# A change to a kernel

A Trainium2 kernel in raw Bass. Each change is traced through the code before it is run; then its result is given, and at the end why.

## The inputs

From the reference program:

~~~python
kernel_name = 'mk_seq_postln_d2_jaxref_r8_359c28'
~~~

The reference program's inputs, by name, type and shape:

~~~text
L0_attn_x: float32 [4, 512, 256]
L0_attn_Wq: float32 [256, 256]
L0_attn_Wk: float32 [256, 256]
L0_attn_Wv: float32 [256, 256]
L0_attn_Wp: float32 [256, 256]
L0_attn_bp: float32 [256]
L0_ffn_router_w: float32 [256, 8]
L0_ffn_router_b: float32 [8]
L0_ffn_expert_w: float32 [8, 256, 256]
L0_ffn_expert_b: float32 [8, 256]
L0_ffn_out_w: float32 [256, 256]
L0_ffn_out_b: float32 [256]
L1_attn_w_q: float32 [256, 2048]
L1_attn_w_kv: float32 [256, 1024]
L1_attn_w_dense: float32 [2048, 256]
L1_ffn_router_w: float32 [8, 256]
L1_ffn_w1: float32 [1024, 256]
L1_ffn_b1: float32 [1024]
L1_ffn_w2: float32 [256, 1024]
L1_ffn_b2: float32 [256]
~~~

## The kernel

This version passes the check below. Parts that the changes do not touch are left out, as marked.

~~~python
from contextlib import ExitStack
import concourse.bass as bass
from concourse import mybir
F32 = mybir.dt.float32
BF16 = mybir.dt.bfloat16
ALU = mybir.AluOpType
ACT = mybir.ActivationFunctionType
AX = mybir.AxisListType
P = 128
E = 256
KE = E // P
NB = 4
TOK = 512
TT = TOK // P
NT = NB * TT
HEADS = 16
D0 = E // HEADS
D1 = 128
NH = NB * HEADS
VC = D0 + 1
NX = 8
# ... lines 22 to 25 left out
CH = 1024
NCH = 19
# ... lines 28 to 31 left out
S_OFF = {1: 0, 0: 256, 2: 384, 3: 768}
S_COLS = 1280
# ... lines 34 to 50 left out
DVE_X = 5
# ... lines 52 to 81 left out
POOL_HALVES = {slot - 3: half for slot, half in enumerate(
    (n, part) for n in range(NCH) for part in range(2) if part == 1 or n % 2 == 0)}
SPLIT_AT = {n: slot for slot, (n, part) in POOL_HALVES.items() if part == 1}
ACT_HIGH = {SPLIT_AT[n] - 1: n for n in range(1, NCH, 2)}
# ... lines 86 to 98 stand in the diff
    steps = []
    for n in range(NF + AHEAD):
# ... lines 101 to 103 left out
            steps.append(("outputs", n - AHEAD))
    return steps
# ... lines 106 to 112 stand in the diff
    with ctx:
        def sb(name, shape, dt=F32):
# ... lines 115 to 117 left out
        def ds(start, size):
            return slice(start, start + size)
# ... lines 120 to 122 left out
        w_hi = sb("w_hi", [P, NCH * CH + HEADS * NX], BF16)
        w_lo = sb("w_lo", [P, NCH * CH + HEADS * NX], BF16)
        wqkv_hi = sb("wqkv_hi", [P, KE, 3 * E], BF16)
        wqkv_lo = sb("wqkv_lo", [P, KE, 3 * E], BF16)
        scr = sb("scr", [P, 16384])
        att = sb("att", [P, 4 * S_COLS])
# ... lines 129 to 133 left out
        ones_b = sb("ones_b", [P, P], BF16)
# ... lines 135 to 140 left out
        rw_f = sb("rw_f", [P, 2, KE * NX])
        rw_hi = sb("rw_hi", [P, 2, KE * NX], BF16)
        rw_lo = sb("rw_lo", [P, 2, KE * NX], BF16)
# ... lines 144 to 163 left out
        def dense_rows(w):
            return w[:, WD:WD + HEADS * DW].rearrange("p (h c) -> p h c", c=DW)
        def chunk_at(w, n):
            if n in DENSE_CHUNKS:
                first = 4 * (n - DENSE_CHUNKS[0])
                return dense_rows(w)[:, first:first + 4, 0:E]
            return w[:, ds(n * CH + (HEADS * NX if n > DENSE_CHUNKS[-1] else 0), CH)]
        def staged(n):
            part = stage[:, ds((n % 2) * CH, CH)]
            return part.rearrange("p (h c) -> p h c", c=E) if n in DENSE_CHUNKS else part
# ... lines 174 to 180 stand in the diff
        v1_hi, v1_lo = w_hi[:, 2048:3072], w_lo[:, 2048:3072]
        ps_hi = [w_hi[:, 3072:3072 + S_COLS], wqkv_hi[:, :, :].rearrange("p k n -> p (k n)")[:, 0:S_COLS]]
        ps_lo = [w_lo[:, 3072:3072 + S_COLS], wqkv_lo[:, :, :].rearrange("p k n -> p (k n)")[:, 0:S_COLS]]
# ... lines 184 to 200 left out
        future, ident_s, future_s = [scr[:, 7968 + 64 * i:8032 + 64 * i].bitcast(BF16) for i in range(3)]
        mask_b, mask_s = past[:, 0, :], past[:, 1, :]
        v_tok = scr[:, 7168:7424]
        v_pos = [scr[:, 7424 + 272 * i:7696 + 272 * i].rearrange("p (u k d) -> p u k d", u=4, d=VC) for i in range(2)]
        probs = [att[:, 2 * S_COLS * i:2 * S_COLS * (i + 1)] for i in range(2)]
# ... lines 206 to 211 stand in the diff
        def tiles(base, n, width, dt=F32):
            return [scr[:, base + width * i:base + width * (i + 1)].bitcast(dt) if dt != F32
                    else scr[:, base + width * i:base + width * (i + 1)] for i in range(n)]
        rcc = scr[:, 7168:7168 + NH * TT].rearrange("p (u q) -> p u q", q=TT)
# ... lines 216 to 233 left out
        after = s_sb[1][:, 384:1280]
# ... lines 235 to 244 left out
        bank = [ctx.enter_context(nc.psum_tensor(f"bank{i}", [P, 512], F32)) for i in range(8)]
# ... lines 246 to 254 left out
        ch_done = sem("ch_done")
        eb_ready = sem("eb_ready")
# ... lines 257 to 288 left out
        ld_fold = sem("ld_fold")
# ... lines 290 to 298 left out
        def _(sp):
# ... lines 300 to 307 left out
            sp.dma_start(consts[:, P:CONSTS], const_d[:, P:CONSTS]).then_inc(ld_c, 16)
            sp.dma_start(xt_f[:, 1, :], x_t_d[:, 1, :]).then_inc(ld_x[1], 16)
            sp.wait_ge(w_lo_d, KE)
            for cc in range(2):
                sp.dma_start(stage[:, cc * CH:cc * CH + CH], wall_d[:, cc * CH:cc * CH + CH]).then_inc(ld_ch[cc], 16)
            sp.wait_ge(c_ready, C_ALL)
# ... lines 314 to 323 left out
            def load_small(i):
                if i == 0:
                    sp.dma_start(bp_bc[:, :], bp_d.partition_broadcast(P)).then_inc(ld_bp, 16)
                else:
                    sp.dma_start(*small[i - 1]).then_inc(ld_b, 16)
            def load_x(b):
                sp.wait_ge(x_lo_d, x_pieces(b - 1))
                sp.dma_start(xt_f[:, b % 2, :], x_t_d[:, b, :]).then_inc(ld_x[b % 2], 16)
            def load_chunk(cc):
                sp.wait_ge(ch_done, cc - 1)
                sp.dma_start(stage[:, (cc % 2) * CH:(cc % 2) * CH + CH],
                             wall_d[:, cc * CH:cc * CH + CH]).then_inc(ld_ch[cc % 2], 16)
            def v_out(g):
                sp.wait_ge(a["vt"], g + 1)
                sp.dma_start(v_dram[g * P:(g + 1) * P, :], v_tok).then_inc(v_wr, 16)
            def v_back(g):
                hold(sp, a["pv"], 3 * (g - 1))
                sp.wait_ge(v_wr, 16 * (g + 1))
# ... lines 342 to 345 left out
            for p in SLOTS:
# ... lines 347 to 360 left out
                if p == EB_SLOT:
                    sp.wait_ge(eb_ready, 1)
                    sp.wait_ge(a["vp"], NT)
                    for q in range(4):
# ... lines 365 to 370 stand in the diff
                    sp.wait_ge(*ready)
                    sp.dma_start_transpose(dst[u % 2][:, :].rearrange("p (b q) -> p b q", q=P), src[u % 2]
# ... lines 373 to 383 stand in the diff
                sp.dma_start_transpose(
                    chosen_t[:, b * TT * TOK:(b + 1) * TT * TOK].rearrange("p (b q) -> p b q", q=P),
                    chosen[:, b * TT * TOK:(b + 1) * TT * TOK]).then_inc(turned_picks[b], 16)
            for t, n in DEVIATIONS:
                if t < ALONE:
                    sp.wait_ge(e["x"], t + n)
                else:
                    sp.wait_ge(e["xl"], t - ALONE + 1)
                sp.dma_start(out_d[:, t:t + n, :],
                             x_tok[:, t * E:(t + n) * E].rearrange("p (t e) -> p t e", e=E)).then_inc(out_done, 16)
            sp.wait_ge(out_done, 16 * len(DEVIATIONS))
        @block.tensor
        def _(pe):
            def mm3(out, l_hi, l_lo, r_hi, r_lo, start, stop, check=False):
# ... lines 398 to 403 stand in the diff
            def l0_project(g):
                pe.wait_ge(x_lo_d, 1 if g == 0 else x_pieces(g // TT + 1))
                hold(pe, a["plo"], 2 * g)
                hold(pe, a["vc"], g - 3)
                for k, (hi, lo) in enumerate(tokens(g)):
# ... lines 409 to 422 left out
            def l0_stack(g, which):
# ... lines 424 to 440 left out
                last.then_inc(a[("tq", "tk")[which]], 1)
            def l0_scores(p, chunk):
# ... lines 443 to 448 left out
                for i, (qt, col) in enumerate(S_CHUNKS[chunk]):
# ... lines 450 to 459 left out
                    for h in range(2):
                        last = pe.matmul(out[h][:, col:col + w], q_stack[g % 2][half(h), ds(j * TOK + qt * P, P)],
                                         k_stack[g % 3][half(h), ds(j * TOK, w)], start=False, stop=True,
                                         skip_group_check=True)
                        if i == len(S_CHUNKS[chunk]) - 1:
                            last.then_inc(a["s"], 1)
            def l0_row_maxima(p):
# ... lines 467 to 471 left out
                pe.matmul(bank[2][:, :], ident_b[:, :], q_stack[g % 2][:, ds(j * TOK, TOK)], start=True, stop=False,
                          skip_group_check=True)
# ... lines 474 to 477 left out
            def l0_turned_scores(p, chunk):
# ... lines 479 to 482 left out
                for i, (kt, col) in enumerate(K_CHUNKS[chunk]):
# ... lines 484 to 492 left out
                    for h in range(2):
                        last = pe.matmul(out[h][:, col:col + w], k_stack[g % 3][half(h), ds(j * TOK + kt * P, P)],
                                         q_max[p % 2][half(h), kt * P:TOK], start=False, stop=True,
                                         skip_group_check=True)
                        if i == len(K_CHUNKS[chunk]) - 1:
                            last.then_inc(a["st"], 1)
            def l0_context(g, chunk):
# ... lines 500 to 510 left out
                last.then_inc(a["pv"], 1)
            def l0_context_turns(g):
                pe.wait_ge(a["pve"], g + 1)
                for qt in range(TT):
                    last = pe.transpose(bank[6][:, qt * P:(qt + 1) * P], ctx_t[:, qt * P:(qt + 1) * P], ident_f)
                last.then_inc(a["ct"], 1)
# ... lines 517 to 522 stand in the diff
                        l0_turned_scores(p, chunk)
                    if chunk == 0 and j == 0 and 0 <= g - 1 < NT:
                        l0_context(g - 1, 2)
# ... lines 526 to 537 left out
                    for what, t in early(p, chunk):
# ... lines 539 to 545 left out
                        elif what == "first":
                            if t == 0:
                                pe.wait_ge(ch_done, 1)
# ... lines 549 to 573 left out
            def first_project(t):
                pe.wait_ge(m["tlo"], TURNS.index(("cc", t)) + 1)
# ... lines 576 to 584 stand in the diff
                pe.wait_ge(m["r1"], min(TT * (b + 1) + 1, NT))
                for t in range(TT):
                    hi, lo = tb_hi[(TT * b + t) % TB], tb_lo[(TT * b + t) % TB]
                    for k in range(KE):
                        ks = slice(k * NX, (k + 1) * NX)
# ... lines 590 to 593 left out
            def experts(t, p):
# ... lines 595 to 601 left out
                if p == 0:
                    hold(pe, m["ge"], 4 * t)
                    for q in (1, 2, 3, 0):
                        rows = slice(32 * q, 32 * q + 3)
# ... lines 606 to 614 left out
            pe.wait_ge(ch_done, NCH)
            pe.wait_ge(eb_moved, 12 * 16)
            pe.wait_ge(a["vc"], NT)
            def l1_project(which, g, j=0):
# ... lines 619 to 633 left out
                else:
                    for k in range(KE):
                        base = WKV + k * 1024 + (g % 4) * P if which == "k" else WQ + k * 2048 + (g % 4) * TOK + j * P
                        last = mm3(out[:, :], w_hi[:, ds(base, P)], w_lo[:, ds(base, P)],
                                   xt_hi[:, k, ds(tok, TOK)], xt_lo[:, k, ds(tok, TOK)],
                                   k == 0, k == KE - 1)
# ... lines 640 to 645 stand in the diff
                    pe.wait_ge(m["ge"], 4 * NT)
                    l1_project("k", 0)
# ... lines 648 to 693 left out
            def turned_span(pt, kt, q0, n):
                first = S_OFF[q0] // P + kt
                blocks = pt[:, :].rearrange("p (b q) -> p b q", q=P)
                return blocks[:, first:first + 3 * (n - 1) + 1:3, :]
            def l1_pv(g, j):
# ... lines 699 to 704 left out
                for kt, q0, n in L1_SPANS:
                    vs = ds(vb + kt * P, P)
                    out = bank[6][:, q0 * P:(q0 + n) * P].rearrange("p (b q) -> p b q", q=P)
                    hi, lo = turned_span(pt_hi[j % 2], kt, q0, n), turned_span(pt_lo[j % 2], kt, q0, n)
                    pe.matmul(out, v1_hi[:, vs], hi, start=(kt, q0) == (0, 0), stop=False, skip_group_check=True)
# ... lines 710 to 732 stand in the diff
                    cs = ds(cb + hd * TOK, P)
                    ws = slice(WD + hd * DW, WD + (hd + 1) * DW)
                    last = mm3(out, ct_hi[:, cs], ct_lo[:, cs], w_hi[:, ws], w_lo[:, ws], hd == 0, hd == HEADS - 1, True)
                    if hd == 0:
                        for k in range(KE):
                            xs, ks = ds((g - TT) * P, P), slice(k * NX, (k + 1) * NX)
                            mm3(out[:, E:DW], xt_hi[:, k, xs], xt_lo[:, k, xs], router_hi[:, ks], router_lo[:, ks],
                                False, False, True)
                return last
# ... lines 742 to 748 stand in the diff
                if part == 1:
                    last.then_inc(c["o"], 1)
            def last_dense(t, h0, h1):
                if t == DONE + 1 and h0 == 0:
                    pe.wait_ge(c["od"], t)
                    pe.wait_ge(e["lgc"], DONE)
                pe.wait_ge(c["clo"], HEADS * (NB - 1) + h1)
# ... lines 756 to 758 left out
            def add_rows(t):
                pe.matmul(bank[DENSE_BANKS[t % TT]][:, 0:E], ident_f, x_tok[:, t * E:(t + 1) * E], start=False, stop=True,
                          skip_group_check=True).then_inc(e["sum"], 1)
            def l1_group(g, dense):
                for j in range(4):
# ... lines 764 to 771 left out
                    if is_last(g) and j >= 2:
                        if j == 2:
                            pe.wait_ge(c["plo"], NH)
                        last_dense(DONE, 6 * (j - 2), 6 * (j - 1))
                    if behind >= 2:
# ... lines 777 to 787 stand in the diff
                        l1_scores(*((g, j + 1) if j < 3 else (g + 1, 0)), 1)
            pe.wait_ge(m["tlo"], len(TURNS))
# ... lines 790 to 803 left out
            def ranks():
# ... lines 805 to 810 left out
                pe.matmul(rank, ones_b[:, :], half_x.unsqueeze(1).to_broadcast([P, 2, P]), start=True, stop=False,
                          skip_group_check=True)
                pe.matmul(rank, upper_b[:, :], picks[:, :, :], start=False, stop=False, skip_group_check=True)
                pe.wait_ge(e["cntb"], 1)
                pe.matmul(rank[:, 0:P], count_b[:, 0:P], past_b, start=False, stop=False, skip_group_check=True)
# ... lines 816 to 825 stand in the diff
                    pe.wait_ge(e["rlo"], t // TT + 1)
                    if t == 0:
                        pe.wait_ge(e["iotad"], 1)
                cs = slice(t * E + k * P, t * E + (k + 1) * P)
# ... lines 830 to 843 left out
            def outputs(i):
                pe.wait_ge(e["hlo"], i + 1)
                for t in range(TT):
                    ts = slice(t * P, (t + 1) * P)
                    ws = slice(W2 + i * E, W2 + (i + 1) * E)
                    last = mm3(bank[2 + t // 2][:, (t % 2) * E:(t % 2 + 1) * E], h_hi[i % HB][:, ts],
                               h_lo[i % HB][:, ts], w_hi[:, ws], w_lo[:, ws],
# ... lines 851 to 857 stand in the diff
                if t >= 8:
                    if t - 8 in SHARED:
# ... lines 860 to 873 stand in the diff
            l1_pv(NT - 1, 2)
            last_dense(DONE + 1, 0, 13)
            last_dense(DONE + 3, 0, 13)
            l1_pv(NT - 1, 3)
            for t, head in ((DONE, 12), (DONE + 1, 13), (DONE + 2, 12), (DONE + 3, 13)):
                last_dense(t, head, HEADS - 1)
            for t in range(DONE, NT):
                last_dense(t, HEADS - 1, HEADS)
            pe.wait_ge(e["lgc"], NT)
# ... lines 883 to 891 stand in the diff
                    gather(k, t)
            for what, i in ffn_steps():
                if what == "hidden":
# ... lines 895 to 905 stand in the diff
                return act.activation(out, in_, ACT.Copy)
            def w_high(k):
                act.wait_ge(ld_w[k], 16)
                copy(wqkv_hi[:, k, :], wqkv_f[:, k * 3 * E:(k + 1) * 3 * E]).then_inc(w_hi_d, 1)
# ... lines 910 to 917 left out
            def parts(ap):
                return ap.rearrange("p (c d) -> p c d", d=D0)
            def l0_parts_high(g):
                hold(act, a["tk"], g - 1)
                act.wait_ge(a["proj"], g + 1)
                copy(q_tok[g % 2][:, :, Q_HI:Q_HI + D0], parts(bank[6][:, 0:E])).then_inc(a["phi"], 1)
                copy(k_tok[g % 2][:, :, K_HI:K_HI + D0], parts(bank[6][:, E:2 * E])).then_inc(a["phi"], 1)
# ... lines 925 to 929 left out
            def l0_query_maxima(p):
                hold(act, a["st"], 6 * (p - 1))
                act.wait_ge(a["nm"], p + 1)
                copy(q_max[p % 2], bank[2][:, :]).then_inc(a["qt"], 1)
# ... lines 934 to 941 left out
            def l0_context(g):
                act.wait_ge(a["pv"], 3 * g + 3)
                copy(ctx_t, bank[6][:, :]).then_inc(a["pve"], 1)
# ... lines 945 to 947 left out
            def weights_high(n):
                act.wait_ge(ld_ch[n % 2], 16 * (n // 2 + 1))
                copy(chunk_at(w_hi, n), staged(n)).then_inc(ch_hi[n % 2], 1)
# ... lines 951 to 1005 left out
            def l1_high(which, g, j=0):
                half = (g % 2) * TOK
                if which == "q":
                    hold(act, c["s"], 12 * g + 3 * j - 3)
                    hold(act, c["proj"], 4 * g + j + 1)
                    copy(qt_hi[j % 2], bank[4][:, :]).then_inc(c["phi"], 1)
                elif which == "k":
                    hold(act, c["kv"], 2 * g + 1)
                    copy(k1_hi[:, ds(half, TOK)], bank[5][:, :]).then_inc(c["kvh"], 1)
                else:
                    hold(act, c["kv"], 2 * g + 2)
                    copy(v1_hi[:, ds(half, TOK)], bank[5][:, :]).then_inc(c["kvh"], 1)
# ... lines 1018 to 1047 left out
            def l1_context_high(g, j):
# ... lines 1049 to 1051 left out
                copy(ct_hi[:, ds(at, TOK)], bank[6][:, :]).then_inc(c["chi"], 1)
            def l1_group(g):
                for j in range(4):
# ... lines 1055 to 1060 left out
                        l1_high("q", *((g, j + 2) if j < 2 else (g + 1, j - 2)))
                    if behind >= 2:
# ... lines 1063 to 1072 stand in the diff
                copy(row_hi[:, rows], x_tok[:, rows]).then_inc(e["rhi"], 1)
            for g in range(NT):
# ... lines 1075 to 1083 left out
            copy(count_b, bank[5][:, 0:2 * P]).then_inc(e["cntb"], 1)
            act.wait_ge(c["rstd"], DONE + 1)
# ... lines 1086 to 1089 left out
            copy(row_hi[:, DONE * E:NT * E], x_tok[:, DONE * E:NT * E]).then_inc(e["rhi"], 1)
# ... lines 1091 to 1093 left out
            for k in range(KE):
                act.wait_ge(e["buf"], k + 1)
                copy(xt_hi[:, k, 0:TOK], bank[(3, 6)[k]][:, :]).then_inc(e["bhi"], 1)
            for n in range(NF):
# ... lines 1098 to 1101 left out
                copy(h_hi[n % HB], hf[n % HB]).then_inc(e["hhi"], 1)
            for i in range(2):
                act.wait_ge(e["y"], NF + i)
                copy(y_hi[:, 2 * i * E:2 * (i + 1) * E], bank[2 + i][:, :]).then_inc(e["yhi"], 1)
            def share(t):
                i = SHARED.index(t)
                act.wait_ge(e["z"], t + 1)
                act.wait_ge(e["gates"], 1)
                hold(act, e["add"], i - 1)
                act.activation(y_share[i % 2], bank[BACK_BANKS[t % 8]][:, 0:E], ACT.Copy, scale=g1[:, t:t + 1]
                               ).then_inc(e["shr"], 1)
            def norms(t0, n):
                act.wait_ge(e["rstd"], DEVIATIONS.index((t0, n)) + 1)
                for t in range(t0, t0 + n):
# ... lines 1116 to 1128 stand in the diff
            def __init__(self, eng, semaphore, base):
                self.eng, self.sem, self.base, self.n = eng, semaphore, base, 0
            def __call__(self, ins):
                ins.then_inc(self.sem, 1)
                self.n += 1
                hold(self.eng, self.sem, self.base + self.n)
        def router_max(dve, chain, logits, n, lgd):
            w = n * NX
            chain(dve.tensor_reduce(r1c[:, 2, 0:n], logits, AX.X, ALU.max))
            dve.tensor_tensor(rt[:, 0, 0:w].rearrange("p (t x) -> p t x", x=NX), logits,
                              r1c[:, 2, 0:n].unsqueeze(2).to_broadcast([P, n, NX]), ALU.subtract).then_inc(lgd, 1)
# ... lines 1140 to 1164 left out
        def _(dve):
            def low(out, bank_cols, hi):
                return dve.tensor_tensor(out, bank_cols, hi, ALU.subtract)
# ... lines 1168 to 1171 left out
            def w_low(k):
                dve.wait_ge(w_hi_d, k + 1)
                low(wqkv_lo[:, k, :], wqkv_f[:, k * 3 * E:(k + 1) * 3 * E], wqkv_hi[:, k, :]).then_inc(w_lo_d, 1)
# ... lines 1175 to 1180 left out
            def parts(ap):
# ... lines 1182 to 1239 left out
            def turned_low(kind, t):
# ... lines 1241 to 1248 left out
                low(lo, kt(bank[turn_bank(i)][:, 0:E]), hi).then_inc(m["tlo"], 1)
            chain = Chain(dve, m["dve"], 0)
            def context(t):
                b, q = t // TT, t % TT
                if t >= 2:
                    dve.wait_ge(m["tp"], TURNS.index(("cc", t - 2)) + 1)
                dve.tensor_tensor(cc[t % 2].rearrange("p (h d) -> p h d", d=D0),
# ... lines 1256 to 1265 stand in the diff
                    dve.wait_ge(m["xb"], t + 1)
                dve.tensor_tensor(rows, bank[2 if which == 1 else 3][:, 0:E], rows, ALU.add).then_inc(m[f"r{which}"], 1)
                dve.wait_ge(m[f"r{which}"], t + 1)
                chain(dve.bn_stats(stats[:, slot, :], rows))
                dve.bn_aggr(mv[:, slot, :], stats[:, slot, :]).then_inc(m[f"agg{which}"], 1)
            def norm(t, which):
                rows = x_tok[:, t * E:(t + 1) * E]
                slot = 2 * (which - 1) + t % 2
                dve.wait_ge(m[f"rstd{which}"], t + 1)
                dve.tensor_scalar(rows, rows, mv[:, slot, 0:1], rstd[:, slot:slot + 1], ALU.subtract, ALU.mult
                                  ).then_inc(m[f"x{which}"], 1)
            def sums_inverse(half):
                heads = slice(half * NH // 2, (half + 1) * NH // 2)
# ... lines 1279 to 1282 left out
            def route(b):
                dve.wait_ge(m["lg"], b + 1)
                tiles_b = slice(b * TT, (b + 1) * TT)
                dve.tensor_tensor(lg[:, tiles_b, :], bank[2][:, 0:TT * NX].rearrange("p (t x) -> p t x", x=NX),
                                  rb_bc[:, :].unsqueeze(1).to_broadcast([P, TT, NX]), ALU.add).then_inc(m["lgc"], 1)
# ... lines 1288 to 1293 left out
            def gate(b):
# ... lines 1295 to 1300 left out
                dve.tensor_tensor(gates[:, tiles_b, :], row(1), wide(3), ALU.mult).then_inc(m["gates"], 1)
# ... lines 1302 to 1345 left out
            def mix(t, p):
# ... lines 1347 to 1352 left out
                for x in range(2 * p, min(2 * p + 2, DVE_X)):
                    part = ge[p][:, (x % 2) * E:(x % 2 + 1) * E]
# ... lines 1355 to 1427 left out
            def l1_context_low(g, j):
# ... lines 1429 to 1431 left out
                low(ct_lo[:, ds(at, TOK)], bank[6][:, :], ct_hi[:, ds(at, TOK)]).then_inc(c["clo"], 1)
            def l1_join(t):
                rows = x_tok[:, ds(t * E, E)]
                i = 0
                hold(dve, c["o"], t + 1)
                dve.tensor_tensor(rows, bank[7][:, 0:E], rows, ALU.add).then_inc(c["od"], 1)
                dve.tensor_copy(lg[:, t, :], bank[7][:, E:DW]).then_inc(e["lgc"], 1)
                hold(dve, c["od"], t + 2)
                dve.bn_stats(stats[:, i, :], rows).then_inc(c["st"], 1)
                hold(dve, c["st"], t + 1)
                dve.bn_aggr(mv[:, i, :], stats[:, i, :]).then_inc(c["mv"], 1)
            def l1_norm(t):
                rows = x_tok[:, ds(t * E, E)]
# ... lines 1445 to 1463 stand in the diff
                    behind = 4 * g + j if is_first(g) else 2
                    ahead = 3 - j if is_last(g) else 4
# ... lines 1466 to 1475 left out
                        maxima(c, *((g, j + 1) if j < 3 else (g + 1, 0)), 0, D1 ** -0.5)
                    if 0 < g < NT - 1 and j < 2:
# ... lines 1478 to 1487 stand in the diff
            maxima(c, 0, 0, 0, D1 ** -0.5)
            l1_group(0, False)
# ... lines 1490 to 1498 left out
            first, second = [picks[:, k * NT:(k + 1) * NT, :] for k in range(2)]
# ... lines 1500 to 1519 left out
            dve.wait_ge(e["lgc"], DONE)
# ... lines 1521 to 1527 left out
            for t in range(DONE, NT):
                dve.wait_ge(c["o"], t + 1)
                dve.tensor_copy(lg[:, t, :], bank[DENSE_BANKS[t % TT]][:, E:DW]).then_inc(e["lgc"], 1)
# ... lines 1531 to 1533 left out
            for k in range(2):
                ks = slice(k * NT, (k + 1) * NT)
# ... lines 1536 to 1548 left out
            def deviation(t):
                i, rows = t - DONE, bank[DENSE_BANKS[t % TT]][:, 0:E]
                dve.wait_ge(e["sum"], i + 1)
                dve.bn_stats(stats[:, i, :], rows).then_inc(c["st"], 1)
                dve.wait_ge(c["st"], t + 1)
# ... lines 1554 to 1561 stand in the diff
            dve.wait_ge(e["rhi"], NB)
            low(row_lo[:, rows], x_tok[:, rows], row_hi[:, rows]).then_inc(e["rlo"], 1)
            dve.wait_ge(c["rstd"], DONE + 1)
# ... lines 1565 to 1574 left out
            dve.tensor_tensor(g1[:, :], kept[:, 0:NT], r1c[:, 3, :], ALU.mult).then_inc(e["gates"], 1)
            for k in range(KE):
                dve.wait_ge(e["bhi"], k + 1)
                low(xt_lo[:, k, 0:TOK], bank[(3, 6)[k]][:, :], xt_hi[:, k, 0:TOK]).then_inc(e["blo"], 1)
            for n in range(NF):
                dve.wait_ge(e["hhi"], n + 1)
                low(h_lo[n % HB], hf[n % HB], h_hi[n % HB]).then_inc(e["hlo"], 1)
            for i in range(2):
                dve.wait_ge(e["yhi"], i + 1)
                cols = slice(2 * i * E, 2 * (i + 1) * E)
                low(y_lo[:, cols], bank[2 + i][:, :], y_hi[:, cols]).then_inc(e["ylo"], 1)
            def add(t):
                rows = x_tok[:, t * E:(t + 1) * E]
# ... lines 1588 to 1590 left out
                dve.scalar_tensor_tensor(rows, bank[BACK_BANKS[t % 8]][:, 0:E], g1[:, t:t + 1], rows,
                                         ALU.mult, ALU.add).then_inc(e["yr"], 1)
                dve.wait_ge(e["yr"], i)
            def measure(t):
                if t in SHARED:
                    dve.wait_ge(e["add"], SHARED.index(t) + 1)
                chain(dve.bn_stats(stats_t[:, t, :], x_tok[:, t * E:(t + 1) * E]))
                dve.bn_aggr(mv_t[:, t, :], stats_t[:, t, :]).then_inc(e["agg"], 1)
            def last_norm(t):
                rows = x_tok[:, t * E:(t + 1) * E]
                dve.wait_ge(e["rstd"], DEVIATIONS.index((t, 1)) + 1)
# ... lines 1602 to 1611 left out
        def _(pool):
            pool.memset(ones_b[:, :], 1.0).then_inc(c_ready, 1)
# ... lines 1614 to 1649 left out
            def l0_split_maxima(p):
                pool.wait_ge(a["max"], 6 * (p + 1))
                hold(pool, a["nm"], p - 1)
                rest, first = nm_r[:, p % 2, :, :], nm0[:, p % 2, :, :]
# ... lines 1654 to 1659 left out
            def add_bias(i):
# ... lines 1661 to 1664 left out
                rows = x_tok[:, 2 * i * E:2 * (i + 1) * E].rearrange("p (t e) -> p t e", e=E)
# ... lines 1666 to 1711 left out
            def mix(t, p):
# ... lines 1713 to 1717 left out
                for x in range(max(2 * p, DVE_X), 2 * p + 2):
                    share = pc[t % 2] if x == DVE_X else pc_x[x % 2]
# ... lines 1720 to 1734 left out
            def add_out_bias(t):
                rows = x_tok[:, t * E:(t + 1) * E]
# ... lines 1737 to 1753 left out
            def l1_group(g, dense):
                for j in range(4):
# ... lines 1756 to 1758 left out
                    for qt in L1_ORDER:
                        at = slice(S_OFF[qt], S_OFF[qt] + (qt + 1) * P)
                        pool.tensor_scalar(ps_hi[j % 2][:, at], s_sb[j % 2][:, at], rr[:, j % 2, qt:qt + 1], 1.0,
                                           ALU.mult, ALU.mult).then_inc(c["row"], 1)
# ... lines 1763 to 1766 left out
            def rows_low(b):
                rows = slice(b * TT * E, (b + 1) * TT * E)
# ... lines 1769 to 1774 left out
            def gated_bias(t):
                rows = x_tok[:, t * E:(t + 1) * E]
# ... lines 1777 to 1779 left out
                pool.tensor_tensor(rows, rows, b2g[t % 2], ALU.add).then_inc(e["xb"], 1)
# ... lines 1781 to 1784 left out
            def deviations(t0, n):
                ts = slice(t0, t0 + n)
                pool.wait_ge(e["agg"], max(MEASURES.index(t) for t in range(t0, t0 + n)) + 1)
# ... lines 1788 to 1794 left out
            def add_share(t):
                rows, i = x_tok[:, t * E:(t + 1) * E], SHARED.index(t)
                pool.wait_ge(e["xb"], t + 1)
# ... lines 1798 to 1809 stand in the diff
    import numpy as np
    import concourse.bacc as bacc
    from concourse.bass_utils import run_bass_kernel_spmd
    v = {n: np.asarray(x) for n, x in inputs.items()}
    def rows(w):
# ... lines 1815 to 1845 left out
~~~

## The check

Each version is built for the chip and then run in the instruction-level simulator with its race detector on. The run must end, and the outputs must be finite and agree with the reference within bounds. A version can fail by a data race, a semaphore race, a deadlock, NaN or inf, wrong values, a read of memory that it has not written, or a refusal by the build. The simulator fills memory that was never written with NaN and refuses most reads of bytes that still belong to an earlier tile.

## Change 1, to the kernel above

~~~diff
--- before.py
+++ after.py
@@ -86,13 +86,14 @@
 AHEAD = 2
 HB = AHEAD + 1
 FILL = 6
+FIRST_FILL, MIX_FILL = (4, 7), 7
 DENSE_BANKS = (4, 7, 0, 1)
 TURN_BANKS = (2, 3, 5, 2)
 BACK_BANKS = (4, 6, 7, 5, 0, 1, 2, 3)
 DONE = NT - TT
-SHARED = (1, 4, 7, 10, 13)
-JOINED = (0, 2, 3, 5, 6, 8, 9, 11, 12, 14, 15)
-MEASURES = (0, 2, 3, 1, 5, 6, 4, 8, 7, 9, 11, 10, 12, 14, 13, 15)
+SHARED = (1, 3, 5, 7, 9)
+JOINED = (0, 2, 4, 6, 8, 10, 11, 12, 13, 14, 15)
+MEASURES = (0, 2, 1, 4, 3, 6, 5, 8, 7, 10, 9, 11, 12, 13, 14, 15)
 DEVIATIONS = ((0, 4), (4, 4), (8, 4), (12, 2), (14, 1), (15, 1))
 ALONE = 14
 def ffn_steps():
@@ -106,7 +107,7 @@
 WP, OUTW, EXPW, WQ, WKV, WD, W1, W2 = 0, 512, CH, 5 * CH, 9 * CH, 11 * CH, 15 * CH + HEADS * NX, 17 * CH + HEADS * NX
 DW = E + NX
 DENSE_CHUNKS = range(11, 15)
-FOLD_FROM, FOLD_LOADS = 12, 32
+MEAN_AT, FOLD_AT = 1, range(6, 14)
 FAR = -1e30
 def build(nc, x_tok_d, x_t_d, wqkv_d, wall_d, const_d, bp_d, outb_d, b2_d, rb_d, eb_d, rw0_d, rw1_d, b1_d, out_d):
     ctx = ExitStack()
@@ -174,7 +175,6 @@
         spare = past[:, :, :].rearrange("p i c -> p (i c)").bitcast(F32)
         router_f, rstd_x = spare[:, 0:KE * NX], spare[:, 32:32 + NT]
         router_hi, router_lo = [spare[:, 16 + 8 * i:24 + 8 * i].bitcast(BF16) for i in range(2)]
-        wd_t = [scr[:, 4096 + 2048 * i:6144 + 2048 * i].bitcast(BF16).rearrange("p (b q) -> p b q", q=P) for i in range(2)]
         qt_hi = [w_hi[:, TOK * i:TOK * (i + 1)] for i in range(2)]
         qt_lo = [w_lo[:, TOK * i:TOK * (i + 1)] for i in range(2)]
         k1_hi, k1_lo = w_hi[:, 1024:2048], w_lo[:, 1024:2048]
@@ -206,6 +206,8 @@
         v_dram = nc.dram_tensor("v_by_token", (NB * TOK, E), F32, kind="Internal").ap()
         wqkv_f = scr[:, 14336:14336 + KE * 3 * E]
         stage = scr[:, 14336:16384]
+        wd_t = [part.bitcast(BF16).rearrange("p (b q) -> p b q", q=P)
+                for part in (att[:, S_COLS:S_COLS + 2048], stage)]
         eb_f = scr[0:16, 6400:6528]
         eb_p = scr[0:16, 6528:6720].bitcast(BF16).rearrange("p (i d) -> p i d", i=3)
         eb_r = scr[0:16, 6720:6976].rearrange("p (i d) -> p i d", i=2)
@@ -365,6 +367,12 @@
                         for i in range(3):
                             sp.dma_start(eb3[32 * q + i:32 * q + i + 1, :], eb_p[4 * q:4 * q + 4, i, :]
                                          ).then_inc(eb_moved, 16)
+            sp.wait_ge(ch_done, NCH)
+            sp.wait_ge(a["pv"], 3 * NT)
+            for hd in range(HEADS):
+                for part, w in enumerate((w_hi, w_lo)):
+                    sp.dma_start_transpose(wd_t[part][:, KE * hd:KE * (hd + 1), :], w[:, ds(WD + hd * DW, E)]
+                                           ).then_inc(ld_fold, 16)
             def l1_turns(u):
                 hold(sp, c["pv"], u - 1)
                 for src, dst, ready in ((ps_hi, pt_hi, (c["row"], 4 * u + 4)), (ps_lo, pt_lo, (c["tlo"], u + 1))):
@@ -373,11 +381,6 @@
                                            ).then_inc(l1_turned[u % 2], 16)
             for u in range(NH):
                 l1_turns(u)
-                for hd in range(HEADS):
-                    for part, w in enumerate((w_hi, w_lo)):
-                        if (2 * hd + part) // 3 + 1 == u:
-                            sp.dma_start_transpose(wd_t[part][:, KE * hd:KE * (hd + 1), :],
-                                                   w[:, ds(WD + hd * DW, E)]).then_inc(ld_fold, 16)
             sp.wait_ge(c["o"], NT)
             for b in range(NB):
                 sp.wait_ge(e["pick"], TT * (b + 1))
@@ -398,6 +401,10 @@
                 pe.matmul(out, l_hi, r_hi, start=start, stop=False, skip_group_check=check)
                 pe.matmul(out, l_hi, r_lo, start=False, stop=False, skip_group_check=check)
                 return pe.matmul(out, l_lo, r_hi, start=False, stop=stop, skip_group_check=check)
+            def keep_busy(n, out):
+                for _ in range(n):
+                    pe.matmul(out[:, :], ones_b[:, :], ones_b[:, :].unsqueeze(1).to_broadcast([P, TT, P]),
+                              start=True, stop=True)
             def tokens(g):
                 t0 = g * P
                 return [(xt_hi[:, k, ds(t0, P)], xt_lo[:, k, ds(t0, P)]) for k in range(KE)]
@@ -517,6 +524,8 @@
             def l0_slot(p):
                 g, j = divmod(p, 2)
                 for chunk in range(3):
+                    if p == -2 and chunk < len(FIRST_FILL):
+                        keep_busy(FIRST_FILL[chunk], bank[3])
                     if 0 <= p + 2 < NP:
                         l0_scores(p + 2, chunk)
                     if 0 <= p < NP:
@@ -576,9 +585,33 @@
                 hold(pe, m["r1"], t)
                 hold(pe, m["lgc"], (t - 1) // TT)
                 project(bank[2][:, 0:E], ta_hi[t % 2], ta_lo[t % 2], WP).then_inc(m["o1"], 1)
+            def router_mean():
+                for i, part in enumerate((rw_hi, rw_lo)):
+                    for k in range(KE):
+                        last = pe.matmul(bank[3][:, E:DW], ones_b[:, :], part[:, 1, k * NX:(k + 1) * NX],
+                                         start=(i == 0 and k == 0), stop=(i == 1 and k == KE - 1), skip_group_check=True)
+                last.then_inc(e["mean"], 1)
+            def fold_router(heads):
+                pe.wait_ge(ld_fold, 16 * 2 * HEADS)
+                for hd in heads:
+                    for k in range(KE):
+                        ks = slice(k * NX, (k + 1) * NX)
+                        last = mm3(bank[3][:, E + hd * NX:E + (hd + 1) * NX], wd_t[0][:, hd * KE + k, :],
+                                   wd_t[1][:, hd * KE + k, :], router_hi[:, ks], router_lo[:, ks], k == 0, k == KE - 1, True)
+                if heads[-1] == HEADS - 1:
+                    last.then_inc(e["fold"], 1)
             def second_project(t):
                 pe.wait_ge(m["tlo"], TURNS.index(("cm", t)) + 1)
                 hold(pe, m["r2"], t)
+                if t == MEAN_AT:
+                    router_mean()
+                if t == MEAN_AT + 1:
+                    pe.wait_ge(e["router"], 1)
+                if t in FOLD_AT:
+                    first = 2 * FOLD_AT.index(t)
+                    fold_router(range(first, first + 2))
+                if t == FOLD_AT[-1] + 1:
+                    pe.wait_ge(e["folded"], 1)
                 project(bank[3][:, 0:E], tc_hi[t % 2], tc_lo[t % 2], OUTW).then_inc(m["o2"], 1)
             def logits(b):
                 pe.wait_ge(m["tlo"], TURNS.index(("x1", TT * b + TT - 1)) + 1)
@@ -640,6 +673,8 @@
                 last.then_inc(c["proj" if which == "q" else "kv"], 1)
             for n in STEPS[len(EARLY):]:
                 here, ahead, behind = 0 <= n < NT, n + LEAD + 1, n - 1
+                if n == 0:
+                    keep_busy(MIX_FILL, bank[6])
                 if 0 <= n + LEAD < NT:
                     turn_mix("x1", n + LEAD)
                 if n == NT:
@@ -710,23 +745,6 @@
                     pe.matmul(out, v1_hi[:, vs], lo, start=False, stop=False, skip_group_check=True)
                     last = pe.matmul(out, v1_lo[:, vs], hi, start=False, stop=(kt == TT - 1), skip_group_check=True)
                 last.then_inc(c["pv"], 1)
-            def router_mean():
-                pe.wait_ge(eb_ready, 1)
-                for i, part in enumerate((rw_hi, rw_lo)):
-                    for k in range(KE):
-                        last = pe.matmul(bank[7][:, 0:NX], ones_b[:, :], part[:, 1, k * NX:(k + 1) * NX],
-                                         start=(i == 0 and k == 0), stop=(i == 1 and k == KE - 1))
-                last.then_inc(e["mean"], 1)
-            def fold_router(heads):
-                pe.wait_ge(e["router"], 1)
-                pe.wait_ge(ld_fold, 16 * FOLD_LOADS)
-                for hd in heads:
-                    for k in range(KE):
-                        ks = slice(k * NX, (k + 1) * NX)
-                        last = mm3(bank[7][:, hd * NX:(hd + 1) * NX], wd_t[0][:, hd * KE + k, :], wd_t[1][:, hd * KE + k, :],
-                                   router_hi[:, ks], router_lo[:, ks], k == 0, k == KE - 1, True)
-                if heads[-1] == HEADS - 1:
-                    last.then_inc(e["fold"], 1)
             def dense_heads(out, g, heads):
                 cb = ((g // 4 + 1) % 2) * HEADS * TOK + (g % 4) * P
                 for hd in heads:
@@ -742,7 +760,6 @@
             def l1_dense(g, part):
                 hold(pe, c["clo"], HEADS * (g // TT) - (HEADS // 2 if part == 0 else 0))
                 if part == 0:
-                    pe.wait_ge(e["folded"], 1)
                     hold(pe, c["od"], g - TT + 1)
                     hold(pe, e["lgc"], g - TT)
                 last = dense_heads(bank[7][:, 0:DW], g, range(part * HEADS // 2, (part + 1) * HEADS // 2))
@@ -777,11 +794,6 @@
                         l1_pv(*((g, j - 2) if j >= 2 else (g - 1, j + 2)))
                     if 0 < g < NT - 1 and j < 2:
                         l1_project("kv"[j], g + 1)
-                    if u == TT:
-                        router_mean()
-                    if FOLD_FROM <= u < 4 * TT:
-                        first = 4 * (u - FOLD_FROM)
-                        fold_router(range(first, first + 4))
                     if dense and j >= 2:
                         l1_dense(g, j - 2)
                     if ahead >= 1:
@@ -816,10 +828,6 @@
                 pe.matmul(rank[:, P:2 * P], count_b[:, 0:P], same_b, start=False, stop=False, skip_group_check=True)
                 pe.matmul(rank[:, P:2 * P], count_b[:, P:2 * P], past_b, start=False, stop=True, skip_group_check=True
                           ).then_inc(e["rank"], 1)
-            def keep_busy(n):
-                for _ in range(n):
-                    pe.matmul(bank[6][:, :], ones_b[:, :], ones_b[:, :].unsqueeze(1).to_broadcast([P, TT, P]),
-                              start=True, stop=True)
             def gather(k, t):
                 if k == 0:
                     pe.wait_ge(e["pick"], t + 1)
@@ -851,7 +859,7 @@
                                i == 0 and t % 2 == 0, i == NF - 1 and t % 2 == 1, True)
                     if t == TT - 1 or (t == 1 and i == NF - 1):
                         last.then_inc(e["y"], 1)
-            def give_back(t, parts):
+            def give_back(t):
                 out = bank[BACK_BANKS[t % 8]][:, 0:E]
                 if t % TT == 0:
                     pe.wait_ge(turned_picks[t // TT], 16)
@@ -860,14 +868,13 @@
                         pe.wait_ge(e["shr"], SHARED.index(t - 8) + 1)
                     else:
                         pe.wait_ge(e["yr"], JOINED.index(t - 8) + 1)
-                for i in parts:
+                for i in range(TT):
                     if t == 0 and i % 2 == 0:
                         pe.wait_ge(e["ylo"], i // 2 + 1)
                     back = chosen_t[:, t * TOK + i * P:t * TOK + (i + 1) * P]
                     pe.matmul(out, back, y_hi[:, i * E:(i + 1) * E], start=(i == 0), stop=False)
                     last = pe.matmul(out, back, y_lo[:, i * E:(i + 1) * E], start=False, stop=(i == TT - 1))
-                if i == TT - 1:
-                    last.then_inc(e["z"], 1)
+                last.then_inc(e["z"], 1)
             pe.wait_ge(c["max"], 3 * NH)
             iota_rows()
             last_dense(DONE + 2, 0, 12)
@@ -883,9 +890,9 @@
             for t in range(DONE, NT):
                 add_rows(t)
             ranks()
-            keep_busy(FILL)
-            for k in range(KE):
-                for t in range(DONE):
+            keep_busy(FILL, bank[6])
+            for t in range(DONE):
+                for k in range(KE):
                     gather(k, t)
             for k in range(KE):
                 for t in range(DONE, NT):
@@ -895,11 +902,8 @@
                     hidden(i)
                 else:
                     outputs(i)
-            for parts in (0, 1), (2, 3):
-                for t in range(TT):
-                    give_back(t, parts)
-            for t in range(TT, NT):
-                give_back(t, range(TT))
+            for t in range(NT):
+                give_back(t)
         @block.scalar
         def _(act):
             def copy(out, in_):
@@ -1063,10 +1067,6 @@
                         l1_context_high(*((g, j - 2) if j >= 2 else (g - 1, j + 2)))
                     if 0 < g < NT - 1 and j < 2:
                         l1_high("kv"[j], g + 1)
-                    if u == 4 * TT:
-                        act.wait_ge(e["fold"], 1)
-                        copy(dense_rows(w_hi)[:, :, E:DW], bank[7][:, 0:HEADS * NX].rearrange("p (h c) -> p h c", c=NX)
-                             ).then_inc(e["fhi"], 1)
             def rows_high(b):
                 rows = slice(b * TT * E, (b + 1) * TT * E)
                 act.wait_ge(c["x"], TT * (b + 1))
@@ -1116,13 +1116,10 @@
                     rows = x_tok[:, t * E:(t + 1) * E]
                     act.activation(rows, rows, ACT.Identity, bias=shift_t[:, t:t + 1], scale=rstd_t[:, t:t + 1]
                                    ).then_inc(e["x"], 1)
-            share(1)
-            share(4)
+            for t in SHARED:
+                share(t)
             norms(0, 4)
-            share(7)
-            share(10)
             norms(4, 4)
-            share(13)
             norms(8, 4)
             norms(12, 2)
         class Chain:
@@ -1256,10 +1253,29 @@
                                   ctx0[:, b * HEADS:(b + 1) * HEADS, q, 0:D0],
                                   rcc[:, b * HEADS:(b + 1) * HEADS, q:q + 1].to_broadcast([P, HEADS, D0]), ALU.mult
                                   ).then_inc(m["cc"], 1)
+            def center_router():
+                dve.wait_ge(e["mean"], 1)
+                chain = Chain(dve, e["dve"], 0)
+                for k in range(KE):
+                    ks = slice(k * NX, (k + 1) * NX)
+                    chain(dve.scalar_tensor_tensor(router_f[:, ks], bank[3][:, E:DW], -1.0 / E, rw_f[:, 1, ks],
+                                                   ALU.mult, ALU.add))
+                chain(dve.tensor_copy(router_hi[:, :], router_f[:, :]))
+                dve.tensor_tensor(router_lo[:, :], router_f[:, :], router_hi[:, :], ALU.subtract).then_inc(e["router"], 1)
+            def folded():
+                rows = bank[3][:, E:E + HEADS * NX].rearrange("p (h c) -> p h c", c=NX)
+                dve.wait_ge(e["fold"], 1)
+                dve.tensor_copy(dense_rows(w_hi)[:, :, E:DW], rows).then_inc(e["fhi"], 1)
+                dve.wait_ge(e["fhi"], 1)
+                low(dense_rows(w_lo)[:, :, E:DW], rows, dense_rows(w_hi)[:, :, E:DW]).then_inc(e["folded"], 1)
             def joined(t, which):
                 rows = x_tok[:, t * E:(t + 1) * E]
                 slot = 2 * (which - 1) + t % 2
                 dve.wait_ge(m[f"o{which}"], t + 1)
+                if which == 2 and t == MEAN_AT:
+                    center_router()
+                if which == 2 and t == FOLD_AT[-1]:
+                    folded()
                 if which == 1 and t % TT == 0:
                     dve.wait_ge(xb_done, 2 * (t // TT + 1))
                 if which == 2:
@@ -1445,19 +1461,6 @@
                 hold(dve, c["rstd"], t + 1)
                 dve.tensor_scalar(rows, rows, mv[:, 0, 0:1], rstd_x[:, t:t + 1], ALU.subtract, ALU.mult
                                   ).then_inc(c["x"], 1)
-            def center_router():
-                dve.wait_ge(e["mean"], 1)
-                chain = Chain(dve, e["dve"], 0)
-                for k in range(KE):
-                    ks = slice(k * NX, (k + 1) * NX)
-                    chain(dve.scalar_tensor_tensor(router_f[:, ks], bank[7][:, 0:NX], -1.0 / E, rw_f[:, 1, ks],
-                                                   ALU.mult, ALU.add))
-                chain(dve.tensor_copy(router_hi[:, :], router_f[:, :]))
-                dve.tensor_tensor(router_lo[:, :], router_f[:, :], router_hi[:, :], ALU.subtract).then_inc(e["router"], 1)
-            def folded_low():
-                dve.wait_ge(e["fhi"], 1)
-                low(dense_rows(w_lo)[:, :, E:DW], bank[7][:, 0:HEADS * NX].rearrange("p (h c) -> p h c", c=NX),
-                    dense_rows(w_hi)[:, :, E:DW]).then_inc(e["folded"], 1)
             def l1_group(g, dense):
                 for j in range(4):
                     u = 4 * g + j
@@ -1478,10 +1481,6 @@
                         l1_low("kv"[j], g + 1)
                     if g > TT and j == 0:
                         l1_norm(g - TT - 1)
-                    if u == TT + 1:
-                        center_router()
-                    if u == 4 * TT:
-                        folded_low()
                     if dense and j == 3:
                         l1_join(g - TT)
             dve.sem_inc(c["od"], 1)
@@ -1554,8 +1553,8 @@
                 dve.bn_aggr(mv[:, i, :], stats[:, i, :]).then_inc(c["mv"], 1)
             for t in range(DONE):
                 choose(t)
-                if t in (3, 4, 5, 6):
-                    deviation(DONE + t - 3)
+                if t in (1, 2, 3, 4):
+                    deviation(DONE + t - 1)
             for t in range(DONE, NT):
                 choose(t)
             rows = slice(DONE * E, NT * E)
@@ -1798,12 +1797,12 @@
                 pool.wait_ge(e["shr"], i + 1)
                 pool.tensor_tensor(rows, rows, y_share[i % 2], ALU.add).then_inc(e["add"], 1)
             add_share(1)
-            add_share(4)
+            add_share(3)
+            add_share(5)
             deviations(0, 4)
             add_share(7)
-            add_share(10)
+            add_share(9)
             deviations(4, 4)
-            add_share(13)
             for t0, n in DEVIATIONS[2:]:
                 deviations(t0, n)
 def kernel(**inputs):
~~~

### Trace

**Step 1. Hunks in order.**
- Constants: `FIRST_FILL, MIX_FILL`; new `SHARED`, `JOINED`, `MEASURES`; `MEAN_AT, FOLD_AT` replace `FOLD_FROM, FOLD_LOADS`.
- `wd_t` moves from `scr[4096:8192]` to `att[:, 1280:3328]` and `stage`.
- SP: 32 weight transposes move ahead of `l1_turns`, behind `ch_done` and `a["pv"]`.
- PE: general `keep_busy`; fills in `l0_slot(-2)` (bank 3) and at `n == 0` (bank 6).
- PE: `router_mean` and `fold_router` move to `second_project`, bank 3 columns from `E`; the `e["folded"]` wait moves there.
- PE: gather goes t-outer; `give_back` unsplit.
- ACT: fold copy removed; shares first, norms after.
- DVE: `center_router` and `folded` enter `joined`; deviations move to t = 1..4.
- Pool: new order of `add_share`.

**Step 2. Shapes of `wd_t`.** Each part has 2048 fp32 columns, so 4096 bf16, or 32 blocks of 128. The index `KE*hd:KE*(hd+1)` ends at 32. Each transpose takes a 128 by 256 bf16 slice into `[P, 2, P]`, a 2-byte dtype into SBUF from SP. The Trainium skill's DMA page allows this on the HWDGE queues. All printed transposes come from SP, so they are one stream.

**Step 3. Are the sources and destinations of the transposes free?** `sp.wait_ge(ch_done, NCH)` waits for 19, the value PE itself waits for, so the staged chunks have been split. Both `w_hi` and `w_lo` dense rows exist and `stage` has been consumed. For `att`, `probs[0]` is 0:2560 and `probs[1]` 2560:5120. The last context is `a["pv"]` = 3*16 = 48, exactly `3 * NT`, so the probabilities have been multiplied. Whether a mix tile lies at `scr[14336:16384]` or in `att` is in lines left out. Layer 1's use of these areas starts only after PE's later projections and scores, which follow the fold in PE order.

**Step 4. Deadlock over `ld_fold`?** PE waits for `16 * 2 * HEADS` = 512 = 32 transposes of 16. SP needs only layer 0's last context and the last chunk. PE finishes its layer 0 slots before the fold at t = 6, so SP can issue everything. All 32 are awaited together, so an intermediate count does not matter.

**Step 5. Removed `eb_ready` wait of `router_mean`.** PE passes `pe.wait_ge(eb_moved, 12 * 16)` before the mix loop. The 4*3 DMAs counted there were issued after `sp.wait_ge(eb_ready, 1)`. So `eb_moved` at 192 implies `eb_ready` at 1, and `rw_hi`, `rw_lo` keep the old guard if `second_project(1)` lies after that wait. The printed loop is `STEPS[len(EARLY):]`; the early list is not printed.

**Step 6. Bank 3, trip t = 1.** `hold(pe, m["r2"], t)` makes DVE's `joined(0, 2)` complete. The mean writes 256:264, four matmuls, start on the first, stop on the last. Then `project` starts on 0:256. By the PSUM page a start clears bits of the whole bank, not data, so the mean stays readable. DVE in `joined(1, 2)` waits `o2` ≥ 2, then `e["mean"]`, reads bank 3, and only later increments `r2` to 2. PE at t = 2 waits `r2` ≥ 2 and `e["router"]`. No PE projection write overlaps the DVE read.

**Step 7. Trips 6 to 13.** `FOLD_AT.index(t)` gives heads 0,1 at t = 6, 6,7 at t = 9, 14,15 at t = 13. Columns run 256 to 384, within 512. Each head's six matmuls end before the next start, and each project is closed before the next fold, so cleared bits break no open group. Could turns destroy the columns? `low(lo, kt(bank[turn_bank(i)][:, 0:E]), hi)` shows that turns use 0:E. The last head increments `e["fold"]`; DVE reads in `joined(13, 2)` before `r2` reaches 14. `second_project(14)` waits `r2` ≥ 14 and `e["folded"]`. No cycle appears, as `fold` precedes `o2`.

**Step 8. New DVE operands.** `tensor_copy` reads one PSUM input and writes SBUF bf16; `dve.wait_ge(e["fhi"], 1)` precedes `low`, which has one PSUM and one SBUF input. `center_router` has the same form as before, with `Chain` waits between dependents. `chain` is local there, so `joined`'s outer chain keeps its count. `router_f` overwrites `past`; the masks' PE readers precede `e["mean"]` in PE order. `l1_dense` without its wait is behind `second_project(14)` on PE, which has seen `folded`.

**Step 9. The fills.** At `n == 0`, bank 6 was last read for layer 0 contexts, and `pe.wait_ge(a["vc"], NT)` stands before the loop. At p = -2, four and seven matmuls write bank 3 and read `ones_b`. `ones_b` is Pool's first `c_ready` increment. Is PE ordered behind it, and is bank 3 unread by another engine then? PE's early waits and the banks of stacks and scores are in left-out lines. Printed layer 0 uses show banks 2 and 6 only. This stays open, without a fault shown.

**Step 10. Gather.** Each t now has k = 0 first, which carries `pe.wait_ge(e["pick"], t + 1)`; k = 1 follows on the same queue. Banks 3 and 6 hold one group each, so alternating them clears nothing of the other. Bank 6 was already filled by `keep_busy(FILL, bank[6])` just before. Deviations at t = 1..4 wait for `e["sum"]`, which PE gives in `add_rows` before ranks, so no choice is needed for it.

**Step 11. The tail.** `give_back(0)` waits `ylo` 1, then 2 at i = 2, so banks 2 and 3 are read before t = 6, 7 write them. t = 9 waits `shr` 1, t = 10 waits `yr` 2, t = 15 waits `shr` 4. ACT: share i holds `add` ≥ i-1, so share(9) needs 3. Pool gives 1, 3, 5 before `deviations(0, 4)`, so ACT's shares are never behind a deviation. `deviations(0, 4)` needs `agg` 5, since 3 sits at index 4 of `MEASURES`; those need `add` ≤ 2. `deviations(4, 4)` needs 9, with `add` ≤ 4, given by `add_share(7)` before it. `deviations(8, 4)` needs 12, with `add` 5, already given. `SHARED` and `JOINED` cover 0..15 once. The DVE loop that calls `add` and `measure` is left out, but both tuples ascend and fit these waits.

**Step 12. Weighing.** No fault is shown. The riskiest accesses are the bank 3 fill at p = -2 and `wd_t` in `stage` during the mix; `ch_done` ≥ 19 closes the chunk side of the latter, while unseen tile bases and early waits remain. The bank 3 fold is closed by `hold(pe, m["r2"], t)` together with the reads placed before `r2` is incremented. The forecast is a pass, with a data race as the main alternative.

Verdict before the run: it passes the check (chance of passing: 77 in 100).

### Result

The version passed the check. It also gave the right result on a Trainium2 chip.

## Why change 1 passed

A near version failed with a data race:

~~~text
PsumBankConflict: PSUM bank conflict (core 0): DVE READ(bank3) and the earlier PE WRITE(bank3) both use PSUM bank 3, partitions 0-31, and nothing orders them: the earlier instruction is PE instruction #4173 and engine DVE is only synchronized with PE instructions through #4167.
Prior Instruction I-5812 :  PE Matmult out=[dt.float32@bank3_set:[[512, 128], [1, 256]]] in=[dt.bfloat16@w_hi_set+768:[[19584, 128], [1, 256]], dt.bfloat16@scr_set+1920:[[32768, 128], [1, 128]]] start_tensor_calc=False stop_tensor_calc=True tile_size=(128, 128) tile_position=(0, 0)  update:S[mix_o2]++1
[cut]
~~~

From that version to this one:

~~~diff
--- before.py
+++ after.py
@@ -1270,11 +1270,11 @@
                 low(dense_rows(w_lo)[:, :, E:DW], rows, dense_rows(w_hi)[:, :, E:DW]).then_inc(e["folded"], 1)
             def joined(t, which):
+                rows = x_tok[:, t * E:(t + 1) * E]
+                slot = 2 * (which - 1) + t % 2
+                dve.wait_ge(m[f"o{which}"], t + 1)
                 if which == 2 and t == MEAN_AT:
                     center_router()
                 if which == 2 and t == FOLD_AT[-1]:
                     folded()
-                rows = x_tok[:, t * E:(t + 1) * E]
-                slot = 2 * (which - 1) + t % 2
-                dve.wait_ge(m[f"o{which}"], t + 1)
                 if which == 1 and t % TT == 0:
                     dve.wait_ge(xb_done, 2 * (t // TT + 1))
~~~

The delicate place is bank 3, which PE and DVE now share for the router sums. At `t == MEAN_AT` and at `FOLD_AT[-1]`, PE issues `project(bank[3][:, 0:E], ...)` straight after `router_mean()` or `fold_router(...)`, while DVE must read columns from `E` on. Disjoint columns do not help: the skill's PSUM page says that two engines in one bank and quadrant collide, and the message applies the same rule.

In this version `dve.wait_ge(m[f"o{which}"], t + 1)` stands before `center_router()` and `folded()`, so the projection has ended before DVE reads. `hold(pe, m["r2"], t)` keeps the next projection behind that read.

The near version had the wait after both calls. At t = 13 DVE then knew PE only through `e["fold"]`. The message fits: DVE was synchronized through #4167, and the unordered write is #4173, six instructions on. `project` is likely two trips of `mm3`, six matmuls, and the printed last one increments `mix_o2`. The printed message does not name the DVE read, but PE's instruction count fits `folded` at t = 13, where #4173 ends `project`. `center_router` at t = 1 has the same order of call and wait, but there `turned_low("x1", 8)` already puts DVE behind the projection.

The trace in hindsight. The forecast was right. What decided it is the `o2` wait before the DVE read: step 6 names it for t = 1 ("waits `o2` ≥ 2"), but the one that mattered is at t = 13.

Step 12 is false in "closed by `hold(pe, m["r2"], t)` together with the reads placed before `r2` is incremented". Both also stand in the near version, which raced; the `o2` wait ahead of the reads is needed too.

Step 6 says too much in "makes DVE's `joined(0, 2)` complete": `r2` is incremented by the add that reads bank 3, and `bn_stats` and `bn_aggr` still follow. Only the bank 3 read is needed there.

Step 7 leaves out `o2` ≥ 14 for `folded`, and it tests turns by columns although conflicts go by bank. The turns' waits are not printed.

Steps 3, 5, 8, 9 and 11 rest partly on left-out lines. The pass settles their doubts for the simulator (`stage` and `att` reuse, the bank 3 fill, the tail order), and the chip run gave the right result. The other counts in the trace recompute correctly.

To carry over. When a side computation is put into spare columns of a PSUM bank that PE keeps writing, check that the other engine waits for the last PE write issued to that bank, not merely for the write of its own columns, and that the next PE write waits for the read.
